# A change to a kernel

A Trainium2 kernel in raw Bass. Each change is traced through the code before it is run; then its result is given, and at the end why.

## The inputs

From the reference program:

~~~python
kernel_name = 'mk_sandwich_d1_jaxref_r8_8b87e7'
~~~

The reference program's inputs, by name, type and shape:

~~~text
L0_attn_hidden_states: float32 [2, 512, 512]
L0_attn_Wq_a: float32 [512, 192]
L0_attn_q_a_ln_w: float32 [192]
L0_attn_Wq_b: float32 [192, 6144]
L0_attn_Wkv_a: float32 [512, 128]
L0_attn_kv_a_ln_w: float32 [64]
L0_attn_Wkv_b: float32 [64, 8192]
L0_attn_Wo: float32 [4096, 512]
L0_ffn_w1q: float32 [1376, 128]
L0_ffn_a1: float32 [2, 512]
L0_ffn_b1: float32 [1376, 2]
L0_ffn_w3q: float32 [1376, 128]
L0_ffn_a3: float32 [2, 512]
L0_ffn_b3: float32 [1376, 2]
L0_ffn_w2q: float32 [512, 344]
L0_ffn_a2: float32 [2, 1376]
L0_ffn_b2: float32 [512, 2]
~~~

## The kernel

This version passes the check below. Parts that the changes do not touch are left out, as marked.

~~~python
import concourse.bass as bass
from concourse import mybir
import numpy as np
F32 = mybir.dt.float32
F32R = mybir.dt.float32r
ALU = mybir.AluOpType
ACT = mybir.ActivationFunctionType
AX = mybir.AxisListType
P = 128
BATCH, SEQ, D = 2, 512, 512
TOK = BATCH * SEQ
TB = TOK // P
QB = SEQ // P
DC = D // P
H, PAIRS = 32, 16
RQ, RKV = 192, 64
NOPE, ROPE, VD = 128, 64, 128
HR = ROPE // 2
LAT = RQ + RKV + ROPE
SCALE = float(NOPE + ROPE) ** -0.5
LN_EPS, RMS_EPS = 1e-5, 1e-6
BIG = 3.0e38
XB = 5
GATE, UP = (5, 6, 0), (7, 2, 1)
YB = (4, 5, 6)
TQ = (XB, 4)
UNITS = 2 * QB
RING = (0, 1, 2, 0, 1, 2, 0, 1, 2, 0, 1, 2, 0, 1, 2, 1)
BACK = [next(d for d in range(1, 17) if RING[k - d] == RING[k]) for k in range(16)]
PU = BATCH * UNITS
WARM = 18
EARLY = {4: ((0, 7, 0),), 5: ((1, 7, 1),), 6: ((2, 7, 2),), 7: ((3, 7, 3), (4, 6, 0)), 10: ((5, 2, 0),)}
NE = 6
WHIGH = PAIRS - 2
HID, RANK = 1376, 2
FOLD = 4
W2C = HID // FOLD
RT = (W2C + P - 1) // P
RROWS = [min(P, W2C - P * r) for r in range(RT)]
SQA_COLS = 2 * 2 * P + 2 * RKV
SQ_COLS = SQA_COLS + 2 * 2 * ROPE
WT0 = 3
SV_COLS = 2 * RKV + 2 * D
LORA_SCALE = 0.5
HALVES = (slice(0, D // 2), slice(D // 2, D))
CST_BYTES = 4 * (3 * SEQ + 8)
class Semaphores(dict):
    __getattr__ = dict.__getitem__
class Map:
    def __init__(self, nc, start, end):
        self.nc, self.at, self.end = nc, start, end
    def take(self, name, shape, dt=F32):
        t = self.nc.alloc_sbuf_tensor_at(name, shape, dt, offset=self.at)
        self.at += (4 * int(np.prod(shape[1:])) + 31) // 32 * 32
        assert self.at <= self.end, (name, self.at, self.end)
        return t
def build(nc, x_d, wa_d, lnw_d, cst_d, kcs_d, sq_d, sv_d, w13_d, bs_d, a13_d, a2_d, w2_d, b2_d, out_d):
    rinv_d = nc.dram_tensor("rinv_scratch", [2, 2, QB, P], F32, kind="Internal").ap()
    wvo_d = nc.dram_tensor("wvo_scratch", [PAIRS, P, D], F32, kind="Internal").ap()
# ... lines 60 to 79 left out
    w2 = att.take("w2", [P, 2, P], F32R)
    kt_hi = att.take("kt_hi", [P, TOK], F32R)
    kt_lo = att.take("kt_lo", [P, TOK], F32R)
    kvn = att.take("kvn", [P, TB, P])
    sv_at = att.at
    sv = att.take("sv", [P, SV_COLS])
    qt_hi = att.take("qt_hi", [P, BATCH, 2, SEQ], F32R)
    qt_lo = att.take("qt_lo", [P, BATCH, 2, SEQ], F32R)
    small = att.take("small", [P, 64])
    qrot = att.take("qrot", [P, 2, SEQ])
    qswp = att.take("qswp", [P, 2, SEQ])
    ss = att.take("ss", [P, 3, SEQ])
    pr = att.take("pr", [P, 4, SEQ])
    rsb = att.take("rsb", [P, 2, SEQ])
    att.at += 32
    pt = att.take("pt", [P, 2, 2, QB, SEQ])
    r16 = qswp[0:4 * QB, 0, 0:P]
    sve = Map(nc, att.at - 4 * 4 * QB * SEQ, att.at).take("sve", [P, NE, SV_COLS])
    pair = Map(nc, att.at + 4 * BATCH * P, att.at + 4 * (BATCH * P + 2 * D + QB * SEQ))
    vs = pair.take("vs", [P, D])
    early = [pr[:, j, :] for j in range(4)] + [ss[:, 2, :], vs[:, :]]
    negmax = small[:, 0:8]
    rsum = small[:, 8:40]
    rinv = small[:, 40:56]
    fir = Map(nc, start + 4 * P + 32 + CST_BYTES, late)
    xa = fir.take("xa", [P, TB, D])
    xn = fir.take("xn", [P, TB, D])
    xt_hi = fir.take("xt_hi", [P, 4, DC, P], F32R)
    xt_lo = fir.take("xt_lo", [P, 4, DC, P], F32R)
    qn = fir.take("qn", [P, TB, 2 * P])
    fi2 = Map(nc, att.at, top)
    kt1 = fi2.take("kt1", [P, BATCH, P])
    wa = fi2.take("wa", [P, DC, LAT])
    wa_hi = fi2.take("wa_hi", [P, DC, LAT], F32R)
    wa_lo = fi2.take("wa_lo", [P, DC, LAT], F32R)
    lnw = fi2.take("lnw", [P, RQ + RKV])
    kcs = fi2.take("kcs", [P, QB, 2, ROPE])
    kra = fir.take("kra", [P, TB, ROPE])
    krb = fir.take("krb", [P, TB, ROPE])
    sqj = fir.take("sqj", [P, 2, RQ])
    st1 = fi2.take("st1", [P, TB, 16])
    wt = fi2.take("wt", [P, 2 * P])
    sqa1 = fi2.take("sqa1", [P, SQA_COLS])
    sqa = (sqa0, sqa1)
# ... lines 124 to 162 left out
    wd = ff3.take("wd", [P, RT, D])
    wd_hi = ff3.take("wd_hi", [P, RT, D], F32R)
    wd_lo = ff3.take("wd_lo", [P, RT, D], F32R)
    z2 = ff3.take("z2", [P, 2, D])
    yo = ff3.take("yo", [P, 2, D])
    st3 = ff3.take("st3", [P, 2, 16])
    st4 = ff3.take("st4", [P, 2, 6])
    bank = [nc.alloc_psum_tensor(f"bank{i}", [P, 512], F32) for i in range(8)]
    def weight(q, part):
        if q in (6, 7):
            return wv2[:, q - 6, part, :]
        return wv[:, (13, 12, 11, 10, 9, 8, None, None, 3, 2, 1, 0, 7, 6, 5, 4)[q], part, :]
    def absorbed(w):
        return bank[6 if isinstance(w, int) and w == 0 else XB]
    def sums(p):
        return rsum[:, 4 * QB * (p % 2):4 * QB * (p % 2 + 1)]
    def sum_of(p, k):
        return sums(p)[:, UNITS + k:UNITS + k + 1] if k < UNITS else sums(p + 1)[:, k - UNITS:k - UNITS + 1]
    def o_bank(b):
        return bank[4] if b else bank[XB]
    def y_bank(t, j=0):
        return bank[UP[0] if j else YB[t % 3]]
    def product(t):
        return t % 2 if t else 6
    def sems(phase, words):
        return Semaphores((n, nc.alloc_semaphore(f"{phase}_{n}")) for n in words.split())
    f = sems("first", """eps_set table_set stats_made_raw ident_zero ident_made wa_in lnw_in cst_in kcs_in stats_made std_made rstd_made xn_made
        x_turned xt_hi_made xt_split wa_hi_made wa_split lat_made squares_summed std_rms_made rstd_rms_made
        q_scaled q_doubled qn_made krot_parts kvn_made kt1_made qk_turned qk_hi_made qk_split""")
    rope = lambda k: sqr[:, :].rearrange("p (k h n) -> p k h n", k=2, h=2)[:, k]
    sve_in = [nc.alloc_semaphore(f"sve_in{j}") for j in range(NE)]
    early_out = [nc.alloc_semaphore(f"early_out{j}") for j in range(NE)]
    x_in = [nc.alloc_semaphore(f"x_in{t}") for t in range(TB)]
    a = sems("attention", """sqa_in0 sqa_in1 sqr_in sv_in wt_made wt_moved wq_made wq_hi_made wq_split rope_hi_made rope_lo_made rope_split q_made q_rotated pe_added qt_hi_made qt_split
        s_made s_masked exp_made p_turned p_moved o_made rinv_made r_made r_moved r_out r_in o_scaled
        wvo_made wvo_moved wvo_out""")
    c = sems("projection", """xn2_made wv_in0 wv_in1 wv_in2 wv_copied wv_hi_made wv_split o_hi_made o_split o_used x1_first x1_in w13_in bs_in a13_in
        dve_step std1_made z_made std2_made half_made fold_made dots_raw dots_made lt_zero y_turned xt2_moved lp_hi_made lp_split""")
    g = sems("forward", """wd_in b2_in a2_in w_hi_made w_split xf_hi_made xf_split bs_hi_made bs_split bs_fixed wd_hi_made wd_split
        gate_made up_made silu_made gu_made la_made fold_added fs_hi_made fs_split l2_hi_made l2_split
        b2_hi_made b2_lo_made b2_split y_made moments_raw moments_made std_made rstd_made shift_made z_made out_made
# ... lines 204 to 207 left out
    with block:
        @block.sync
        def _(sp):
# ... lines 211 to 221 left out
            sp.dma_start(sqa1[:, :], sq_d[1][:, 0:SQA_COLS]).then_inc(a.sqa_in1, 16)
            for j in range(NE):
                sp.dma_start(sve[:, j, :], sv_d[j]).then_inc(sve_in[j], 16)
            sp.dma_start(sv[:, :], sv_d[NE]).then_inc(a.sv_in, 16)
            def send_r(p):
                n = 1 if p == PAIRS else 2
                sp.wait_ge(a.r_moved, p + 1)
                sp.dma_start(rinv_d[0:n].rearrange("s h i q -> (s h i) q"), r16[0:n * UNITS]).then_inc(a.r_out, 16)
                sp.wait_ge(a.r_out, 16 * (p + 1))
                for h in range(2):
                    sp.dma_start(rsb[RKV * h:RKV * (h + 1), 0:n, :],
                                 rinv_d[0:n, h].rearrange("s i q -> s (i q)").unsqueeze(0).to_broadcast([RKV, n, SEQ]))\
                      .then_inc(a.r_in, 16)
            def load_rope(w):
                sp.wait_ge(a.rope_split, w)
                sp.dma_start(sqr[:, :], sq_d[w][:, SQA_COLS:]).then_inc(a.sqr_in, 16)
            def load_factors(w):
                if w - 2 < WT0:
                    sp.wait_ge(a.wq_made, w - 1)
                else:
                    sp.wait_ge(a.wt_made, w - 2 - WT0 + 1)
                sp.dma_start(sqa[w % 2][:, :], sq_d[w][:, 0:SQA_COLS]).then_inc((a.sqa_in0, a.sqa_in1)[w % 2], 16)
            def load_sv(p):
                sp.wait_ge(a.wvo_made, p)
                sp.dma_start(sv[:, :], sv_d[p]).then_inc(a.sv_in, 16)
            def store_wvo(p):
                sp.wait_ge(a.wvo_moved, p + 1)
                sp.dma_start(wvo_d[p], vs[:, :]).then_inc(a.wvo_out, 16)
            for j in range(NE):
                if j == 2:
                    load_rope(1)
                    load_factors(2)
                sp.wait_ge(a.wvo_moved, j + 1)
                sp.dma_start(wvo_d[j], early[j]).then_inc(early_out[j], 16)
            for p in range(PAIRS - 1):
                if p + 2 < PAIRS:
                    load_rope(p + 2)
                if p + 3 < PAIRS:
                    load_factors(p + 3)
                send_r(p)
                if p + NE + 1 < PAIRS:
                    load_sv(p + NE + 1)
                if p + NE < PAIRS:
                    store_wvo(p + NE)
            sp.wait_ge(a.q_made, 4 * PAIRS)
            for k in range(PAIRS // 2):
                if k == 3:
                    send_r(PAIRS - 1)
                if k >= 3:
                    sp.wait_ge(c.wv_split, 2 * (k - 2))
                if k == PAIRS // 2 - 1:
                    sp.wait_ge(a.wvo_out, 16 * (PAIRS - NE))
                    for out in early_out:
                        sp.wait_ge(out, 16)
                sp.dma_start(wv_raw[:, k % 3, :, :], wvo_d[2 * k:2 * k + 2].rearrange("a p n -> p a n"))\
                  .then_inc((c.wv_in0, c.wv_in1, c.wv_in2)[k % 3], 16)
            send_r(PAIRS)
            sp.wait_ge(a.o_made, 2 * PAIRS)
            sp.dma_start(x1[:, 0:2, :], xb[0:2].rearrange("t p d -> p t d")).then_inc(c.x1_first, 16)
            sp.wait_ge(c.wv_split, PAIRS)
# ... lines 282 to 300 left out
        def _(pool):
# ... lines 302 to 309 left out
            def add_rotated(gi, h):
                pool.wait_ge(a.q_rotated, gi + 1)
                nc.gpsimd.tensor_tensor(qrot[RKV:P, h, :], qrot[RKV:P, h, :], qswp[RKV:P, h, :], ALU.add)\
                  .then_inc(a.pe_added, 1)
            def query_lo(gi, b, h, added):
                pool.wait_ge(a.pe_added, added)
                pool.wait_ge(a.qt_hi_made, gi + 1)
                nc.gpsimd.tensor_tensor(qt_lo[:, b, h, P:SEQ], qrot[:, h, P:SEQ], qt_hi[:, b, h, P:SEQ].bitcast(F32), ALU.subtract)\
                  .then_inc(a.qt_split, 1)
            def rope_lo(w):
                pool.wait_ge(a.rope_hi_made, w + 1)
                nc.gpsimd.tensor_tensor(w1_lo[:, :, RKV:P], rope(0), w1_hi[:, :, RKV:P].bitcast(F32), ALU.subtract)\
                  .then_inc(a.rope_lo_made, 1)
                pool.wait_ge(a.rope_lo_made, w + 1)
                nc.gpsimd.tensor_tensor(w2[64:P, :, RKV:P], rope(1)[64:P], w2[64:P, :, RKV:P].bitcast(F32), ALU.subtract)\
                  .then_inc(a.rope_split, 1)
                pool.wait_ge(a.rope_split, w + 1)
            def body(p, last=False):
                for b in (1,) if last else (1, 0):
                    for h in range(2):
                        gi = 4 * p + (2 if b else 4) + h
                        pool.wait_ge(a.qt_split, gi)
                        add_rotated(gi, h)
                        if b and h == 0 and not last:
                            pool.wait_ge(a.pe_added, gi + 1)
                            rope_lo(p + 1)
                        query_lo(gi, b, h, gi + 1)
# ... lines 337 to 376 left out
                        q = (r + 1) % RT
                        pool.wait_ge(g.wd_hi_made, 1)
                        nc.gpsimd.tensor_tensor(wd_lo[:, q, :], wd[:, q, :], wd_hi[:, q, :].bitcast(F32), ALU.subtract)\
                          .then_inc(g.wd_split, 1)
        @block.scalar
        def _(act):
            def lat_view(t):
                return bank[2 + t % 2]
            def weights_hi(w, first=False):
                act.wait_ge(a.wq_made, w + 1)
                act.wait_ge(a.sqr_in, 16 * (w + 1))
                if not first:
                    act.wait_ge(a.q_made, 4 * w)
                pv = absorbed(w)[:, 0:4 * RKV].rearrange("p (k h n) -> p k h n", k=2, h=2)
                nc.scalar.activation(w1_hi[:, :, RKV:P], rope(0), ACT.Copy)
                nc.scalar.activation(w2[:, :, RKV:P], rope(1), ACT.Copy).then_inc(a.rope_hi_made, 1)
                nc.scalar.activation(w1_hi[:, :, 0:RKV], pv[:, 0], ACT.Copy)
                nc.scalar.activation(w2[:, :, 0:RKV], pv[:, 1], ACT.Copy).then_inc(a.wq_hi_made, 1)
            def move_factors(w):
                act.wait_ge(a.wt_made, w - WT0 + 1)
                nc.scalar.activation(wt[:, :], bank[6][:, 0:2 * P], ACT.Copy).then_inc(a.wt_moved, 1)
            def query_hi(gi, b, h, s_done=None):
                act.wait_ge(a.pe_added, gi + 1)
                if s_done is not None:
                    act.wait_ge(a.s_made, s_done)
                nc.scalar.activation(qt_hi[:, b, h, P:SEQ], qrot[:, h, P:SEQ], ACT.Copy).then_inc(a.qt_hi_made, 1)
            def exponent(U, k, s_first=False, old=None):
                n = P * (k % QB + 1)
                act.wait_ge(a.s_masked, U + 1)
                if not s_first:
                    act.wait_ge(a.p_turned, U - 3)
                if old is not None:
                    act.wait_ge(a.rinv_made, old)
                nc.scalar.activation(pr[:, k % 4, 0:n], ss[:, RING[k], 0:n], ACT.Exp, bias=negmax[:, k % 8:k % 8 + 1],
                                     scale=-1.0, accum_out=sum_of(U // PU, k)).then_inc(a.exp_made, 1)
            def move_p(U, k, old=None):
                i, h, b = k % QB, k // QB % 2, k // UNITS
                act.wait_ge(a.p_turned, U + 1)
                if old is not None:
                    act.wait_ge(a.o_made, old)
                nc.scalar.activation(pt[:, b, h, 0:i + 1, i * P:(i + 1) * P],
                                     bank[2 + k % 2][:, 0:(i + 1) * P].rearrange("p (j q) -> p j q", q=P),
                                     ACT.Copy).then_inc(a.p_moved, 1)
            def move_r(p):
                n = UNITS if p == PAIRS else 2 * UNITS
                act.wait_ge(a.r_made, p + 1)
                if p < PAIRS:
                    act.wait_ge(a.p_turned, PU * p + UNITS + 1)
                if p:
                    act.wait_ge(a.o_scaled, 2 * p - 1)
                nc.scalar.activation(r16[0:n], bank[2][0:n, 3 * P:], ACT.Copy).then_inc(a.r_moved, 1)
            def split_weights(q):
                act.wait_ge((c.wv_in0, c.wv_in1, c.wv_in2)[q // 2 % 3], 16 * (q // 6 + 1))
                nc.scalar.activation(weight(q, 0), wv_raw[:, q // 2 % 3, q % 2, :], ACT.Copy)\
                  .then_inc(c.wv_hi_made, 1)
            def split_output(t, hh):
                if t:
                    act.wait_ge(c.o_used, 2 * t + hh - 1)
                if hh:
                    act.wait_ge(a.o_scaled, 2 * PAIRS - (1 if t < QB else 0))
                nc.scalar.activation(o_s[:, hh, 0, :, :], ot[:, t, 8 * hh:8 * hh + 8, :], ACT.Copy)\
                  .then_inc(c.o_hi_made, 1)
            def lora_hi(u):
                act.wait_ge(c.y_turned, u + 1)
                nc.scalar.activation(lx[:, u * P:(u + 1) * P], bank[4][:, 0:P], ACT.Copy,
                                     scale=cst[:, 3 * SEQ:3 * SEQ + 1]).then_inc(c.lp_hi_made, 1)
            def second_deviation(u):
                act.wait_ge(c.dve_step, 9 * u + 7)
                nc.scalar.activation(st2[:, 8:9], st2[:, 7:8], ACT.Sqrt, bias=eps_ln).then_inc(c.std2_made, 1)
            def normalise_sum(u):
                act.wait_ge(c.dve_step, 9 * u + 9)
                if u:
                    act.wait_ge(c.dots_made, u)
                    act.wait_ge(c.fold_made, u)
                nc.scalar.activation(xn2[:, :], x1[:, u, :], ACT.Identity, scale=st2[:, 11:12],
                                     bias=st2[:, 12:13]).then_inc(c.xn2_made, 1)
            def move_turned(u):
                act.wait_ge(c.y_turned, u + 1)
                nc.scalar.activation(xft[:, u * P:(u + 1) * P], bank[4][:, P:2 * P], ACT.Copy).then_inc(c.xt2_moved, 1)
            def body(p, first=False, last=False):
                for k in range(PU):
                    if last and k == 6:
                        split_output(0, 0)
                    if last and k in (13, 14):
                        split_weights(k - 7)
                    if k == UNITS:
                        move_r(p)
                    move_p(PU * p + k, k, 2 * p - 1 + k // UNITS if k % UNITS == 0 and not first else None)
                    n = k + 2
                    if n < PU:
                        exponent(PU * p + n, n, first and n < 4, p if n == UNITS and not first else None)
                    elif not last:
                        exponent(PU * p + n, n - PU, False, p if n == PU and not first else None)
                    if k == (2 if first else 1) and not last:
                        weights_hi(p + 1)
                    if k == 2 and WT0 <= p + 2 < PAIRS:
                        move_factors(p + 2)
                    if k in ((2, 4) if first else (1, 4)):
                        h = k // 4
                        query_hi(4 * p + 2 + h, 1, h, None if first else PU * (p - 1) + UNITS + QB * (h + 1))
                    if k in (9, 12) and not last:
                        h = k // 12
                        query_hi(4 * p + 4 + h, 0, h, PU * p + QB * (h + 1))
                    if k == 10 and p + NE < PAIRS:
                        act.wait_ge(a.wvo_made, p + NE + 1)
                        if first:
                            act.wait_ge(early_out[NE - 1], 16)
                        else:
                            act.wait_ge(a.wvo_out, 16 * p)
                        nc.scalar.activation(vs[:, :], bank[6][:, :], ACT.Copy).then_inc(a.wvo_moved, 1)
            act.wait_ge(f.eps_set, 1)
            nc.scalar.activation(eps[:, 2:3], eps_ln, ACT.Sqrt).then_inc(f.table_set, 1)
            def deviation(t):
                act.wait_ge(f.stats_made, t + 1)
                nc.scalar.activation(st1[:, t, 8:9], st1[:, t, 7:8], ACT.Sqrt, bias=eps_ln).then_inc(f.std_made, 1)
            def move_early(t):
                for j, b, _ in EARLY[t]:
                    act.wait_ge(a.wvo_made, j + 1)
                    nc.scalar.activation(early[j], bank[b][:, :], ACT.Copy).then_inc(a.wvo_moved, 1)
            def turned_hi(u):
                act.wait_ge(f.x_turned, u + 1)
                if u >= 4:
                    act.wait_ge(f.lat_made, u - 3)
                nc.scalar.activation(xt_hi[:, u % 4, :, :], bank[u % 2][:, :].rearrange("p (c n) -> p c n", c=DC),
                                     ACT.Copy).then_inc(f.xt_hi_made, 1)
            deviation(0)
            for t in range(TB + 4):
# ... lines 504 to 517 left out
                if 0 <= t - 4 < TB:
# ... lines 519 to 521 left out
                    if u % QB == 0:
                        nc.scalar.activation(kt1[:, u // QB, :], tq[:, 2 * P:3 * P], ACT.Copy).then_inc(f.kt1_made, 1)
                    nc.scalar.activation(ql_hi[:, :, u * P:(u + 1) * P],
                                         tq[:, 0:2 * P].rearrange("p (c n) -> p c n", c=2), ACT.Copy)
                    nc.scalar.activation(kt_hi[:, u * P:(u + 1) * P], tq[:, 2 * P:3 * P], ACT.Copy)\
                      .then_inc(f.qk_hi_made, 1)
                if t == 0:
                    act.wait_ge(f.wa_in, 16)
                    for k in range(DC):
                        if k == 2:
                            turned_hi(0)
                        nc.scalar.activation(wa_hi[:, k, :], wa[:, k, :], ACT.Copy).then_inc(f.wa_hi_made, 1)
                if t + 1 < TB:
                    deviation(t + 1)
# ... lines 536 to 561 left out
            for t in range(TB + 1):
# ... lines 563 to 583 left out
                if t in (3, 4):
                    nc.scalar.activation(w13_hi[:, t - 3, :], w13[:, t - 3, :], ACT.Copy).then_inc(g.w_hi_made, 1)
                if t == 2:
                    act.wait_ge(c.o_split, 2)
                    act.wait_ge(c.bs_in, 16)
                    nc.scalar.activation(bs_s[:, :], bs[:, :], ACT.Copy, scale=cst[:, 3 * SEQ + 5:3 * SEQ + 6]).then_inc(g.bs_hi_made, 1)
                if t == 3:
                    act.wait_ge(g.b2_in, 16)
                    nc.scalar.activation(b2_s[:, :], b2[:, :], ACT.Copy).then_inc(g.b2_hi_made, 1)
                if t == 5:
                    act.wait_ge(c.o_split, 10)
                    act.wait_ge(c.xt2_moved, QB)
                    nc.scalar.activation(xf_hi[:, 0:SEQ], xft[:, 0:SEQ], ACT.Copy).then_inc(g.xf_hi_made, 1)
            def down_hi(hf, r):
                n = RROWS[r]
                act.wait_ge(g.fold_added, 3 * (3 * hf + r + 1))
                nc.scalar.activation(fs_hi[0:n, hf, r, :], fs[0:n, hf, r, :], ACT.Copy).then_inc(g.fs_hi_made, 1)
            def lora_down_hi(hf):
                act.wait_ge(g.la_made, RT * (hf + 1))
                nc.scalar.activation(l2[:, hf, :], bank[3][:, :], ACT.Copy, scale=LORA_SCALE).then_inc(g.l2_hi_made, 1)
            for hf in range(2):
                for n in range(12):
# ... lines 606 to 618 left out
                    if G == 9:
                        move_turned(TB - 1)
                        lora_hi(TB - 1)
                        act.wait_ge(c.xt2_moved, TB)
                        nc.scalar.activation(xf_hi[:, SEQ:TOK], xft[:, SEQ:TOK], ACT.Copy).then_inc(g.xf_hi_made, 1)
                    if G == 12:
                        act.wait_ge(g.wd_in, 16)
                        nc.scalar.activation(wd_hi[:, :, :], wd[:, :, :], ACT.Copy).then_inc(g.wd_hi_made, 1)
                    if n in (7, 11):
                        down_hi(hf, n // FOLD - 1)
# ... lines 629 to 643 left out
        def _(dve):
            def weights_lo(w):
                dve.wait_ge(a.wq_hi_made, w + 1)
                pv = absorbed(w)[:, 0:4 * RKV].rearrange("p (k h n) -> p k h n", k=2, h=2)
                nc.vector.tensor_tensor(w1_lo[:, :, 0:RKV], pv[:, 0], w1_hi[:, :, 0:RKV].bitcast(F32), ALU.subtract)
                nc.vector.tensor_tensor(w2[64:P, :, 0:RKV], pv[64:P, 1], w2[64:P, :, 0:RKV].bitcast(F32), ALU.subtract)\
                  .then_inc(a.wq_split, 1)
            def rotate_swapped(gi, h, first=False):
                dve.wait_ge(a.q_made, gi + 1)
                if not first:
                    dve.wait_ge(a.pe_added, gi - 1)
                G = bank[6 + h]
                nc.vector.tensor_tensor(qswp[64:96, h, :], G[96:128, :], sin1[96:128, :], ALU.mult)
                nc.vector.tensor_tensor(qswp[96:128, h, :], G[64:96, :], sin1[64:96, :], ALU.mult)
            def rotate_own(gi, h, first=False):
                if not first:
                    dve.wait_ge(a.qt_split, gi - 1)
                    dve.wait_ge(a.s_made, QB * (gi - 2) + 1)
                nc.vector.tensor_tensor(qrot[:, h, :], bank[6 + h][:, :], cos1, ALU.mult).then_inc(a.q_rotated, 1)
            def mask_and_max(U, k, first=False):
                n = P * (k % QB + 1)
                dve.wait_ge(a.s_made, U + 1)
                if BACK[k] == 2 and not first:
                    dve.wait_ge(a.exp_made, U - 1)
                nc.vector.tensor_tensor_reduce(out=ss[:, RING[k], 0:n], in0=bank[k % 2][:, 0:n], in1=mask[:, SEQ - n:SEQ],
                                               scale=-SCALE, scalar=3.4e38, op0=ALU.add, op1=ALU.min,
                                               accum_out=negmax[:, k % 8:k % 8 + 1]).then_inc(a.s_masked, 1)
            def invert(p):
                n = UNITS if p == PAIRS else 2 * UNITS
                dve.wait_ge(a.exp_made, PU * p + n - UNITS if p < PAIRS else PU * PAIRS)
                if p:
                    dve.wait_ge(a.r_made, p)
                nc.vector.reciprocal(rinv[:, 0:n], sums(p)[:, 0:n]).then_inc(a.rinv_made, 1)
            def scale_o(p, b):
                dve.wait_ge(a.r_in, 32 * (p + b + 1))
                dve.wait_ge(a.o_made, 2 * p + b + 1)
                nc.vector.tensor_tensor(ot[:, b * QB:(b + 1) * QB, p, :],
                                        o_bank(b)[:, :].rearrange("p (t n) -> p t n", t=QB),
                                        rsb[:, 1 - b, :].rearrange("p (t n) -> p t n", t=QB), ALU.mult).then_inc(a.o_scaled, 1)
            def split_weights(q):
                raw = wv_raw[:, q // 2 % 3, q % 2, :]
                if q < 6:
                    dve.wait_ge((c.wv_in0, c.wv_in1, c.wv_in2)[q // 2], 16)
                    nc.vector.tensor_copy(weight(q, 0), raw).then_inc(c.wv_copied, 1)
                    dve.wait_ge(c.wv_copied, q + 1)
                else:
                    dve.wait_ge(c.wv_hi_made, q - 5)
                nc.vector.tensor_tensor(weight(q, 1), raw, weight(q, 0).bitcast(F32), ALU.subtract)\
                  .then_inc(c.wv_split, 1)
            def split_output(t, hh):
                dve.wait_ge(c.o_hi_made, 2 * t + hh + 1)
                nc.vector.tensor_tensor(o_s[:, hh, 1, :, :], ot[:, t, 8 * hh:8 * hh + 8, :],
                                        o_s[:, hh, 0, :, :].bitcast(F32), ALU.subtract).then_inc(c.o_split, 1)
            def lora_lo(u):
                dve.wait_ge(c.lp_hi_made, u + 1)
                nc.vector.scalar_tensor_tensor(lx[:, u * P:(u + 1) * P], bank[4][:, 0:P], cst[:, 3 * SEQ + 1:3 * SEQ + 2],
                                               lx[:, u * P:(u + 1) * P].bitcast(F32), ALU.mult, ALU.add)\
                  .then_inc(c.lp_split, 1)
            def body(p, first=False, last=False):
                for k in range(PU):
                    n = k + 2
                    if n < PU or not last:
                        mask_and_max(PU * p + n, n % PU)
                    if k == 7:
                        invert(p)
# ... lines 709 to 712 left out
                    if last and k >= 8:
                        split_weights(k - 8)
                    b, r, gi = (1, k, 4 * p + 2) if k < UNITS else (0, k - UNITS, 4 * p + 4)
                    if k < UNITS or not last:
                        if first and k in (1, 2):
                            rotate_swapped(gi + k - 1, k - 1)
# ... lines 719 to 733 left out
                    if k == (13 if first else 14):
                        scale_o(p, 0)
            nc.vector.memset(sums(0)[:, 0:UNITS], 1.0)
            nc.vector.memset(eps_ln, LN_EPS)
            nc.vector.memset(eps_rms, RMS_EPS).then_inc(f.eps_set, 1)
            def moments(t):
                dve.wait_ge(x_in[t], 16)
                nc.vector.bn_stats(st1[:, t, 0:6], xa[:, t, :]).then_inc(f.stats_made_raw, 1)
                dve.wait_ge(f.stats_made_raw, t + 1)
                nc.vector.bn_aggr(st1[:, t, 6:8], st1[:, t, 0:6]).then_inc(f.stats_made, 1)
            def normalise(t):
                dve.wait_ge(f.std_made, t + 1)
                nc.vector.reciprocal(st1[:, t, 9:10], st1[:, t, 8:9]).then_inc(f.rstd_made, 1)
                dve.wait_ge(f.rstd_made, t + 1)
                nc.vector.tensor_scalar(xn[:, t, :], xa[:, t, :], st1[:, t, 6:7], st1[:, t, 9:10],
                                        ALU.subtract, ALU.mult).then_inc(f.xn_made, 1)
            def turned_lo(u):
                dve.wait_ge(f.xt_hi_made, u + 1)
                nc.vector.tensor_tensor(xt_lo[:, u % 4, :, :], bank[u % 2][:, :].rearrange("p (c n) -> p c n", c=DC),
                                        xt_hi[:, u % 4, :, :].bitcast(F32), ALU.subtract).then_inc(f.xt_split, 1)
# ... lines 754 to 812 left out
            def step(ins, sem):
                steps[0] += 1
                ins.then_inc(sem, 1)
                dve.wait_ge(sem, steps[0])
            def statistics(st, src, sem):
                step(nc.vector.bn_stats(st[:, 0:6], src), sem)
                step(nc.vector.bn_aggr(st[:, 6:8], st[:, 0:6]), sem)
            def second_scale(u):
                dve.wait_ge(c.std2_made, u + 1)
                step(nc.vector.reciprocal(st2[:, 11:12], st2[:, 8:9]), c.dve_step)
                step(nc.vector.tensor_scalar(st2[:, 12:13], st2[:, 6:7], st2[:, 11:12], -1.0, ALU.mult, ALU.mult),
                     c.dve_step)
            def fold_sum(u):
                dve.wait_ge(c.xn2_made, u + 1)
                if u >= 2:
                    dve.wait_ge(c.y_turned, u - 1)
                nc.vector.tensor_reduce(fold[:, u % 2, :], xn2[:, :].rearrange("p (c n) -> p n c", c=DC), AX.X, ALU.add)\
                  .then_inc(c.fold_made, 1)
# ... lines 831 to 847 left out
            def split_gate(n):
                r, k = n // FOLD, n % FOLD
                cols = slice(k * W2C + r * P, k * W2C + r * P + RROWS[r])
                dve.wait_ge(g.w_hi_made, 2)
                nc.vector.tensor_tensor(w13_lo[:, :, cols], w13[:, :, cols], w13_hi[:, :, cols].bitcast(F32),
                                        ALU.subtract).then_inc(g.w_split, 1)
# ... lines 854 to 858 left out
            for t in range(TB + 1):
# ... lines 860 to 893 left out
                if t == 4:
# ... lines 895 to 898 left out
                    dve.wait_ge(g.b2_lo_made, 1)
                    nc.vector.tensor_scalar(b2_s[:, :], b2[:, :], cst[:, 3 * SEQ + 4:3 * SEQ + 5], None, ALU.mult)\
                      .then_inc(g.b2_split, 1)
                if t == 3:
# ... lines 903 to 909 left out
            def down_lo(hf, r):
                n = RROWS[r]
                dve.wait_ge(g.fs_hi_made, 3 * hf + r + 1)
                nc.vector.tensor_tensor(fs_lo[0:n, hf, r, :], fs[0:n, hf, r, :], fs_hi[0:n, hf, r, :].bitcast(F32),
                                        ALU.subtract).then_inc(g.fs_split, 1)
            def lora_down_lo(hf):
                dve.wait_ge(g.l2_hi_made, hf + 1)
                nc.vector.scalar_tensor_tensor(l2[:, hf, :], bank[3][:, :], cst[:, 3 * SEQ + 2:3 * SEQ + 3],
                                               l2[:, hf, :].bitcast(F32), ALU.mult, ALU.subtract).then_inc(g.l2_split, 1)
# ... lines 919 to 954 left out
            def add_sum(u, j=0):
                cols = HALVES[j] if u == TB - 1 else slice(0, D)
                if j == 0:
                    dve.wait_ge(g.z_made, u + 1)
                if u >= 2:
                    dve.wait_ge((g.out_sent0, g.out_sent1)[u % 2], 16 * (u // 2))
                nc.vector.tensor_tensor(yo[:, u % 2, cols], x1[:, u, cols], z2[:, u % 2, cols], ALU.add)\
                  .then_inc(g.out_made, 1)
# ... lines 963 to 986 left out
            add_sum(TB - 1, 1)
            add_sum(TB - 1, 0)
        @block.tensor
        def _(pe):
            def three(out, w_hi, w_lo, x_hi, x_lo, start, stop):
                nc.tensor.matmul(out, w_hi, x_hi, start=start, stop=False)
                nc.tensor.matmul(out, w_hi, x_lo, start=False, stop=False)
                return nc.tensor.matmul(out, w_lo, x_hi, start=False, stop=stop)
            def absorb_query(w):
                factors = sqa[w % 2]
                pe.wait_ge((a.sqa_in0, a.sqa_in1)[w % 2], 16 * (w // 2 + 1))
                for k in range(2):
                    for h in range(2):
                        last = nc.tensor.matmul(absorbed(w)[:, (2 * k + h) * RKV:(2 * k + h + 1) * RKV],
                                                factors[:, (2 * h + k) * P:(2 * h + k + 1) * P],
                                                factors[:, 4 * P + h * RKV:4 * P + (h + 1) * RKV], start=True, stop=True)
                last.then_inc(a.wq_made, 1)
            def multiply_factors(w):
                factors = sqa[w % 2]
                pe.wait_ge((a.sqa_in0, a.sqa_in1)[w % 2], 16 * (w // 2 + 1))
                pe.wait_ge(a.q_rotated, 4 * w - 5)
                for h in range(2):
                    last = nc.tensor.matmul(bank[6][RKV * h:RKV * (h + 1), 0:2 * P],
                                            factors[:, 4 * P + h * RKV:4 * P + (h + 1) * RKV],
                                            factors[:, 2 * h * P:2 * (h + 1) * P], start=True, stop=True)
                last.then_inc(a.wt_made, 1)
            def turn_factors(w):
                pe.wait_ge(a.wt_moved, w - WT0 + 1)
                nc.tensor.transpose(absorbed(w)[:, 0:P], wt[:, 0:P], ident[:, :])
                nc.tensor.transpose(absorbed(w)[:, P:2 * P], wt[:, P:2 * P], ident[:, :]).then_inc(a.wq_made, 1)
            def query(gi, b, h, w=None, first=False):
                if w is not None:
                    pe.wait_ge(a.wq_split, w + 1)
                    pe.wait_ge(a.rope_split, w + 1)
                if not first:
                    pe.wait_ge(a.q_rotated, gi - 1)
                out, tok = bank[6 + h][:, :], slice(b * SEQ, (b + 1) * SEQ)
                three(out, w1_hi[:, h, :], w1_lo[:, h, :], ql_hi[:, 0, tok], ql_lo[:, 0, tok], True, False)
                nc.tensor.matmul(out, w2[:, h, :], ql_hi[:, 1, tok], start=False, stop=False)
                nc.tensor.matmul(out, w2[:, h, :], ql_lo[:, 1, tok], start=False, stop=True).then_inc(a.q_made, 1)
            def scores(U, k, gi, first=False):
                i, h, b = k % QB, k // QB % 2, k // UNITS
                if i == 0:
                    pe.wait_ge(a.pe_added, gi + 1)
                    if U in (0, UNITS):
                        pe.wait_ge(f.kt1_made, b + 1)
                if i == 1:
# ... lines 1034 to 1036 left out
                if i == 0:
                    nc.tensor.matmul(bank[k % 2][:, 0:P], qrot[:, h, 0:P], kt1[:, b, :], start=True, stop=True)\
                      .then_inc(a.s_made, 1)
                    return
                keys = slice(b * SEQ, b * SEQ + (i + 1) * P)
                three(bank[k % 2][:, 0:(i + 1) * P], qt_hi[:, b, h, i * P:(i + 1) * P], qt_lo[:, b, h, i * P:(i + 1) * P],
                      kt_hi[:, keys], kt_lo[:, keys], True, True).then_inc(a.s_made, 1)
            def turn_p(U, k, first=False, r=None):
                pe.wait_ge(a.exp_made, U + 1)
                if not first:
                    pe.wait_ge(a.p_moved, U - 1)
                if r is not None:
                    turn_r(r)
                for j in range(k % QB + 1):
                    last = nc.tensor.transpose(bank[2 + k % 2][:, j * P:(j + 1) * P], pr[:, k % 4, j * P:(j + 1) * P],
                                               ident[:, :])
                last.then_inc(a.p_turned, 1)
            def output(p, b):
                pe.wait_ge(a.p_moved, UNITS * (2 * p + b + 1))
                if p:
                    pe.wait_ge(a.o_scaled, 2 * p + b - 1)
                for j in range(QB):
                    for h in range(2):
                        last = nc.tensor.matmul(o_bank(b)[RKV * h:RKV * (h + 1), j * P:SEQ], kvn[:, QB * b + j, 0:RKV],
                                                pt[:, b, h][:, j, j * P:SEQ], start=(j == 0), stop=(j == QB - 1),
                                                skip_group_check=True)
                last.then_inc(a.o_made, 1)
            def turn_r(p):
                n = UNITS if p == PAIRS else 2 * UNITS
                pe.wait_ge(a.rinv_made, p + 1)
                nc.tensor.transpose(bank[2][0:n, 3 * P:], rinv[:, 0:n], ident[:, :]).then_inc(a.r_made, 1)
            def absorb_output(j, b=XB, w=sv):
                pe.wait_ge(a.sv_in if j >= NE else sve_in[j], 16 * (j - NE + 1) if j >= NE else 16)
                for h in range(2):
                    last = nc.tensor.matmul(bank[b][RKV * h:RKV * (h + 1), :], w[:, h * RKV:(h + 1) * RKV],
                                            w[:, 2 * RKV + h * D:2 * RKV + (h + 1) * D], start=True, stop=True)
                last.then_inc(a.wvo_made, 1)
            def absorb_early(t):
                for j, b, moved in EARLY[t]:
                    if moved:
                        pe.wait_ge(a.wvo_moved, moved)
                    if b == 6:
                        pe.wait_ge(a.wq_split, 1)
                    if b == 2:
                        pe.wait_ge(f.qn_made, TB - 1)
                    absorb_output(j, b, sve[:, j, :])
            def project(t, hh, ks=range(PAIRS // 2)):
                pe.wait_ge(c.o_split, 2 * t + hh + 1)
                if t >= 2 and hh == 0:
                    pe.wait_ge(c.z_made, t - 1)
                for k in ks:
                    q = 8 * hh + k
                    if t == 0:
                        pe.wait_ge(c.wv_split, q + 1)
                    last = three(bank[product(t)][:, :], o_s[:, hh, 0, k, :], o_s[:, hh, 1, k, :],
                                 weight(q, 0), weight(q, 1), q == 0, q == PAIRS - 1)
                if PAIRS // 2 - 1 in ks:
                    last.then_inc(c.o_used, 1)
            def body(p, first=False, last=False):
                for k in range(PU):
                    n = k + 2
                    if n < PU:
                        scores(PU * p + n, n, 4 * p + n // QB)
                    elif not last:
                        scores(PU * p + n, n - PU, 4 * p + 4)
                    if k == 0 and not last:
                        if first:
                            pe.wait_ge(f.qk_split, TB - 1)
                        else:
                            pe.wait_ge(a.o_scaled, 2 * p - 1)
                        if p + 1 < WT0:
                            absorb_query(p + 1)
                        else:
                            turn_factors(p + 1)
                    if k == 2 and not first:
                        if p + 2 < PAIRS:
                            multiply_factors(p + 2)
                        output(p - 1, 1)
                    if k == 5 and WT0 <= p + 2 < PAIRS:
                        pe.wait_ge(a.wt_moved, p + 2 - WT0 + 1)
                    if k in (5, 7) and not last:
                        query(4 * p + 4 + k // 7, 0, k // 7, p + 1)
                    if k == 10:
                        if p + NE < PAIRS:
                            pe.wait_ge(a.q_rotated, 4 * p + 5)
                            absorb_output(p + NE, 6)
                        if not last:
                            pe.wait_ge(a.wq_split, p + 2)
                        output(p, 0)
                    if last and k in (11, 12, 13, 14, 15):
                        project(0, 0, {11: (0,), 12: (1,), 13: (2,), 14: (3, 4), 15: (5,)}[k])
                    if k == 13 and p + NE < PAIRS:
                        pe.wait_ge(a.wvo_moved, p + NE + 1)
                    if k in (13, 15) and not last:
                        query(4 * p + 6 + k // 15, 1, k // 15)
                    if first and k == 0:
                        pe.wait_ge(a.wvo_moved, NE)
                    turn_p(PU * p + k, k, first and k < 2, p if k == UNITS else None)
                    if first and k < 2:
                        if k == 0:
                            pe.wait_ge(f.qk_split, TB)
                        query(2 + k, 1, k)
            def latents(u):
                pe.wait_ge(f.xt_split, u + 1)
                if u >= 2:
                    pe.wait_ge(f.qn_made, u - 1)
                for k in range(DC):
                    if u == 0:
                        pe.wait_ge(f.wa_split, k + 1)
                    last = three(bank[2 + u % 2][:, 0:LAT], xt_hi[:, u % 4, k, :], xt_lo[:, u % 4, k, :],
                                 wa_hi[:, k, :], wa_lo[:, k, :], k == 0, k == DC - 1)
                last.then_inc(f.lat_made, 1)
            pe.wait_ge(f.ident_made, 1)
            for _ in range(WARM):
                nc.tensor.transpose(bank[7][:, 0:P], ident[:, :], ident[:, :])
            for t in range(TB + 4):
                if 0 <= t - 1 < TB:
# ... lines 1154 to 1157 left out
                    for k in range(DC):
                        last = nc.tensor.transpose(bank[u % 2][:, k * P:(k + 1) * P], xn[:, u, k * P:(k + 1) * P],
                                                   ident[:, :])
                    last.then_inc(f.x_turned, 1)
                if 0 <= t - 4 < TB:
# ... lines 1163 to 1167 left out
                    if u >= 2:
                        pe.wait_ge(f.qk_split, u - 1)
                    nc.tensor.transpose(tq[:, 0:P], qn[:, u, 0:P], ident[:, :])
                    nc.tensor.transpose(tq[:, P:2 * P], qn[:, u, P:2 * P], ident[:, :])
                    nc.tensor.transpose(tq[:, 2 * P:3 * P], kvn[:, u, :], ident[:, :]).then_inc(f.qk_turned, 1)
                if t == TB:
                    pe.wait_ge(f.qk_split, QB)
                    pe.wait_ge(a.wvo_moved, NE - 1)
                    for h in range(2):
                        query(h, 0, h, 0 if h == 0 else None, first=True)
                if t == 1 or 1 <= t - 2 < TB:
                    latents(max(t - 2, 0))
# ... lines 1180 to 1190 left out
            body(PAIRS - 1, last=True)
            output(PAIRS - 1, 1)
            def turn_y(u):
                pe.wait_ge(c.fold_made, u + 1)
                pe.wait_ge(c.dots_made, u + 1)
                if u:
                    pe.wait_ge(c.xt2_moved, u)
                    pe.wait_ge(c.lp_split, u)
                nc.tensor.transpose(bank[4][:, P:2 * P], fold[:, u % 2, :], ident[:, :])
                nc.tensor.transpose(bank[4][:, 0:P], lt[:, u % 2, :, :].rearrange("p g n -> p (g n)"), ident[:, :]).then_inc(c.y_turned, 1)
            turn_r(PAIRS)
            pe.wait_ge(a.s_masked, PU * PAIRS)
            project(0, 0, (6, 7))
            project(0, 1)
# ... lines 1205 to 1210 left out
            def hidden(which, G):
                n, tok = G % 12, slice(G // 12 * SEQ, (G // 12 + 1) * SEQ)
                j = n % FOLD * W2C + n // FOLD * P
                return bank[(GATE, UP)[which][G % 3]][0:RROWS[n // FOLD], :], slice(j, j + RROWS[n // FOLD]), tok
            def gate_or_up(which, G):
                out, cols, tok = hidden(which, G)
                three(out, w13_hi[:, which, cols], w13_lo[:, which, cols], xf_hi[:, tok], xf_lo[:, tok], True, False)
            def low_rank(G):
                for j in range(4):
                    out, cols, tok = hidden(j % 2, G + j // 2)
                    nc.tensor.matmul(out, bs_s[32 * j:32 * j + 32, cols], lx[32 * j:32 * j + 32, tok], start=False, stop=True,
                                     tile_position=(32 * j, 0)).then_inc((g.gate_made, g.up_made)[j % 2], 1)
            def lora_down(hf, r):
# ... lines 1224 to 1228 left out
                for k in range(FOLD):
                    last = nc.tensor.matmul(bank[3][32 * k:32 * k + 32, :], a2[0:rows, r, k, :], gu[0:rows, (G + k) % 8, :],
                                            start=(r == 0), stop=(r == RT - 1), tile_position=(0, 32 * k),
                                            skip_group_check=True)
# ... lines 1233 to 1236 left out
            for hf in range(2):
                for n in range(12):
                    G = 12 * hf + n
# ... lines 1240 to 1264 left out
            for t in range(TB):
# ... lines 1266 to 1274 left out
                for j, cols in enumerate(HALVES if t == TB - 1 else (slice(0, D),)):
                    for r in range(RT):
                        n = RROWS[r]
                        three(y_bank(t, j)[:, cols], fs_hi[0:n, hf, r, q:q + P], fs_lo[0:n, hf, r, q:q + P],
                              wd_hi[0:n, r, cols], wd_lo[0:n, r, cols], r == 0, False)
                    nc.tensor.matmul(y_bank(t, j)[:, cols], l2[:, hf, q:q + P], b2_s[:, cols], start=False, stop=True)\
                      .then_inc(g.y_made, 1)
def kernel(**inputs):
    import concourse.bacc as bacc
    from concourse.bass_utils import run_bass_kernel_spmd
    I = {k.removeprefix("L0_"): np.asarray(v) for k, v in inputs.items()}
# ... lines 1286 to 1288 left out
    def put(shape, *parts):
        a = np.zeros(shape, f32)
        for at, v in parts:
            a[at] = v
        return a
    wkv_a = np.concatenate([I["attn_Wkv_a"][:, :RKV], I["attn_Wkv_a"][:, RKV:][:, evens_odds]], 1)
    wa = np.concatenate([I["attn_Wq_a"], wkv_a], 1).reshape(DC, P, LAT).transpose(1, 0, 2)
# ... lines 1296 to 1299 left out
    cst = np.zeros((P, 3 * SEQ + 8), f32)
    cst[:, SEQ - P:SEQ] = np.where(np.arange(P)[None, :] > np.arange(P)[:, None], f32(-BIG), f32(0))
    cst[:64, SEQ:2 * SEQ] = 1
    cst[64:, SEQ:2 * SEQ] = np.concatenate([cos.T, cos.T])
# ... lines 1304 to 1330 left out
    a2r = I["ffn_a2"].reshape(RANK, FOLD, W2C)
    a2 = put((P, RT, FOLD, 32), *[((slice(0, RROWS[r]), r, slice(None), slice(g * RANK, (g + 1) * RANK)),
                                   a2r[:, :, r * P:r * P + RROWS[r]].transpose(2, 1, 0)) for r in range(RT)
                                  for g in range(3)])
# ... lines 1335 to 1340 left out
    args = [nc.dram_tensor(k, v.shape, F32, kind="ExternalInput").ap() for k, v in arrays.items()]
    out = nc.dram_tensor("out", x.shape, F32, kind="ExternalOutput").ap()
    build(nc, *args, out)
    r = run_bass_kernel_spmd(nc, [arrays], core_ids=[0])
    return r.results[0]["out"]
~~~

## The check

Each version is built for the chip and then run in the instruction-level simulator with its race detector on. The run must end, and the outputs must be finite and agree with the reference within bounds. A version can fail by a data race, a semaphore race, a deadlock, NaN or inf, wrong values, a read of memory that it has not written, or a refusal by the build. The simulator fills memory that was never written with NaN and refuses most reads of bytes that still belong to an earlier tile.

## Change 1, to the kernel above

~~~diff
--- before.py
+++ after.py
@@ -97,6 +97,7 @@
     sve = Map(nc, att.at - 4 * 4 * QB * SEQ, att.at).take("sve", [P, NE, SV_COLS])
     pair = Map(nc, att.at + 4 * BATCH * P, att.at + 4 * (BATCH * P + 2 * D + QB * SEQ))
     vs = pair.take("vs", [P, D])
+    pt_even = pair.take("pt_even", [P, QB, SEQ])
     early = [pr[:, j, :] for j in range(4)] + [ss[:, 2, :], vs[:, :]]
     negmax = small[:, 0:8]
     rsum = small[:, 8:40]
@@ -180,6 +181,8 @@
         return sums(p)[:, UNITS + k:UNITS + k + 1] if k < UNITS else sums(p + 1)[:, k - UNITS:k - UNITS + 1]
     def o_bank(b):
         return bank[4] if b else bank[XB]
+    def turned(p, b, h):
+        return pt_even if b and h == 0 and p % 2 == 0 else pt[:, b, h]
     def y_bank(t, j=0):
         return bank[UP[0] if j else YB[t % 3]]
     def product(t):
@@ -256,9 +259,9 @@
             for p in range(PAIRS - 1):
                 if p + 2 < PAIRS:
                     load_rope(p + 2)
+                send_r(p)
                 if p + 3 < PAIRS:
                     load_factors(p + 3)
-                send_r(p)
                 if p + NE + 1 < PAIRS:
                     load_sv(p + NE + 1)
                 if p + NE < PAIRS:
@@ -394,7 +397,7 @@
                 nc.scalar.activation(w2[:, :, 0:RKV], pv[:, 1], ACT.Copy).then_inc(a.wq_hi_made, 1)
             def move_factors(w):
                 act.wait_ge(a.wt_made, w - WT0 + 1)
-                nc.scalar.activation(wt[:, :], bank[6][:, 0:2 * P], ACT.Copy).then_inc(a.wt_moved, 1)
+                nc.scalar.activation(wt[:, :], bank[7][:, 0:2 * P], ACT.Copy).then_inc(a.wt_moved, 1)
             def query_hi(gi, b, h, s_done=None):
                 act.wait_ge(a.pe_added, gi + 1)
                 if s_done is not None:
@@ -414,7 +417,7 @@
                 act.wait_ge(a.p_turned, U + 1)
                 if old is not None:
                     act.wait_ge(a.o_made, old)
-                nc.scalar.activation(pt[:, b, h, 0:i + 1, i * P:(i + 1) * P],
+                nc.scalar.activation(turned(U // PU, b, h)[:, 0:i + 1, i * P:(i + 1) * P],
                                      bank[2 + k % 2][:, 0:(i + 1) * P].rearrange("p (j q) -> p j q", q=P),
                                      ACT.Copy).then_inc(a.p_moved, 1)
             def move_r(p):
@@ -469,7 +472,7 @@
                         exponent(PU * p + n, n - PU, False, p if n == PU and not first else None)
                     if k == (2 if first else 1) and not last:
                         weights_hi(p + 1)
-                    if k == 2 and WT0 <= p + 2 < PAIRS:
+                    if k == 11 and WT0 <= p + 2 < PAIRS:
                         move_factors(p + 2)
                     if k in ((2, 4) if first else (1, 4)):
                         h = k // 4
@@ -477,7 +480,7 @@
                     if k in (9, 12) and not last:
                         h = k // 12
                         query_hi(4 * p + 4 + h, 0, h, PU * p + QB * (h + 1))
-                    if k == 10 and p + NE < PAIRS:
+                    if k == 11 and p + NE < PAIRS:
                         act.wait_ge(a.wvo_made, p + NE + 1)
                         if first:
                             act.wait_ge(early_out[NE - 1], 16)
@@ -1004,9 +1007,9 @@
             def multiply_factors(w):
                 factors = sqa[w % 2]
                 pe.wait_ge((a.sqa_in0, a.sqa_in1)[w % 2], 16 * (w // 2 + 1))
-                pe.wait_ge(a.q_rotated, 4 * w - 5)
+                pe.wait_ge(a.q_rotated, 4 * (w - 2) + 6)
                 for h in range(2):
-                    last = nc.tensor.matmul(bank[6][RKV * h:RKV * (h + 1), 0:2 * P],
+                    last = nc.tensor.matmul(bank[7][RKV * h:RKV * (h + 1), 0:2 * P],
                                             factors[:, 4 * P + h * RKV:4 * P + (h + 1) * RKV],
                                             factors[:, 2 * h * P:2 * (h + 1) * P], start=True, stop=True)
                 last.then_inc(a.wt_made, 1)
@@ -1058,7 +1061,7 @@
                 for j in range(QB):
                     for h in range(2):
                         last = nc.tensor.matmul(o_bank(b)[RKV * h:RKV * (h + 1), j * P:SEQ], kvn[:, QB * b + j, 0:RKV],
-                                                pt[:, b, h][:, j, j * P:SEQ], start=(j == 0), stop=(j == QB - 1),
+                                                turned(p, b, h)[:, j, j * P:SEQ], start=(j == 0), stop=(j == QB - 1),
                                                 skip_group_check=True)
                 last.then_inc(a.o_made, 1)
             def turn_r(p):
@@ -1108,18 +1111,18 @@
                             absorb_query(p + 1)
                         else:
                             turn_factors(p + 1)
-                    if k == 2 and not first:
-                        if p + 2 < PAIRS:
-                            multiply_factors(p + 2)
+                    if last and k == 2:
                         output(p - 1, 1)
-                    if k == 5 and WT0 <= p + 2 < PAIRS:
-                        pe.wait_ge(a.wt_moved, p + 2 - WT0 + 1)
                     if k in (5, 7) and not last:
                         query(4 * p + 4 + k // 7, 0, k // 7, p + 1)
-                    if k == 10:
+                    if k == 11:
                         if p + NE < PAIRS:
                             pe.wait_ge(a.q_rotated, 4 * p + 5)
                             absorb_output(p + NE, 6)
+                        if WT0 <= p + 2 < PAIRS:
+                            multiply_factors(p + 2)
+                        if not first and not last:
+                            output(p - 1, 1)
                         if not last:
                             pe.wait_ge(a.wq_split, p + 2)
                         output(p, 0)
@@ -1127,6 +1130,8 @@
                         project(0, 0, {11: (0,), 12: (1,), 13: (2,), 14: (3, 4), 15: (5,)}[k])
                     if k == 13 and p + NE < PAIRS:
                         pe.wait_ge(a.wvo_moved, p + NE + 1)
+                    if k == 15 and WT0 <= p + 2 < PAIRS:
+                        pe.wait_ge(a.wt_moved, p + 2 - WT0 + 1)
                     if k in (13, 15) and not last:
                         query(4 * p + 6 + k // 15, 1, k // 15)
                     if first and k == 0:
~~~

### Trace

1. The hunks in order.
- `pt_even = pair.take(...)`: a new SBUF tile of [P, 4, 512] fp32 after `vs`.
- `turned(p, b, h)`: selects `pt_even` for b=1, h=0 and even p, otherwise `pt[:, b, h]`.
- Sync loop: `send_r(p)` moves ahead of `load_factors(p + 3)`; semaphores `r_moved`, `r_out`, `r_in`, `sqa_in0/1`.
- `move_factors` reads bank 7 instead of bank 6.
- `move_p` writes through `turned(U // PU, b, h)`.
- ScalarE body: `move_factors` goes from k == 2 to k == 11; the `vs` copy from k == 10 to k == 11.
- `multiply_factors`: `q_rotated` threshold 4w-5 becomes 4(w-2)+6; output goes to bank 7.
- `output` reads through `turned(p, b, h)`.
- PE body: `multiply_factors` and `output(p - 1, 1)` go from k == 2 to k == 11 (for `last`, `output` stays at k == 2); the k == 5 wait on `wt_moved` goes to k == 15; `absorb_output` and `output(p, 0)` go from k == 10 to k == 11.

2. Space of `pt_even`. The `pair` map holds 4·(2·512 + 4·512) = 12288 bytes. `vs` takes 2048 and `pt_even` 8192, so 10240 fits and the assertion holds. From `att.at`, `kt1` covers 0 to 1024, `wa` 1024 to 6144 and `wa_hi` 6144 to 11264. `pt_even` covers 3072 to 11264, over the tails of `wa` and `wa_hi`. Does a first-phase reader remain? The first write is `move_p` at body 0, k=8, after `p_turned` of 9. PE issues that transpose after all of `latents`, whose `f.wa_split` waits follow the GpSimd reads of `wa`. The skill's TensorE page says matmuls complete in program order, so this overlap closes.

3. Initialised bytes of `pt_even`. `move_p` writes rows 0..i at columns iP..(i+1)P for i = 0..3. `output` reads row j from jP to SEQ, which is rows j at columns i ≥ j. Every read block is written, under the same `turned` choice: writer index `U // PU` equals the pair p that the reader passes. Closed.

4. Bank 7 for the factors. `query(gi, b, h)` writes `bank[6 + h]`. At p=1, w=3, the threshold is 4·1+6 = 10, which is after the rotations of gi 8 and 9, the queries issued at k 5 and 7. Bank 7 is therefore free for `multiply_factors(3)`. Bank 6 for `absorb_output(7, 6)` needs `q_rotated` ≥ 9, gi 8. The next bank-7 query is at k == 15, h=1, and now sits behind `pe.wait_ge(a.wt_moved, 1)`. The bank-6 query at k=13 sits behind `wvo_moved` ≥ 8. Closed on paper.

5. Sync order. In trip p=0, `send_r(0)` waits `r_moved` ≥ 1, which comes from ScalarE at body 0, k == 8. `load_factors(3)` then waits `wq_made` ≥ 2, from `absorb_query(1)` at body 0, k=0. Its consumer is `multiply_factors(3)` in body 1, so the later load does not block its own wait.

6. Body 0, ScalarE against PE at k=11. PE issues `absorb_output(6, 6)`, `output(0, 0)`, then `turn_p(11, 11)`. ScalarE's k=11 trip runs `move_p(11)`, which waits `p_turned` ≥ 12, then `exponent(13)`, then the `vs` copy, which waits `wvo_made` ≥ 7. PE needs the `vs` copy only at k == 13 (`wvo_moved` ≥ 7). No cycle arises here. After body 0, `o_made` stands at 1 (from `output(0, 0)`).

7. Body 1, the moved `output(0, 1)`. Does anything between k=2 and k=11 need it earlier? ScalarE's call is untouched by the diff:
`move_p(PU * p + k, k, 2 * p - 1 + k // UNITS if k % UNITS == 0 and not first else None)`.
With `old` set it executes `act.wait_ge(a.o_made, old)`. At p=1, k=0: `old` = 1, met by `output(0, 0)`. At p=1, k=8: `old` = 2·1 - 1 + 1 = 2. The second increment of `o_made` is the last matmul of `output(0, 1)`, now under `if k == 11` with `if not first and not last`.

8. Can PE reach k=11 of body 1 without ScalarE passing k=8? PE runs `turn_p(PU * p + k, k, ...)` at the end of each trip, with `pe.wait_ge(a.p_moved, U - 1)`.
- k=8: U=24, needs `p_moved` ≥ 23. Body 0 gives 16 and body 1's k=0..7 give 8 more, 24 in all: met.
- k=9: U=25, needs 24: met.
- k=10: U=26, needs 25. The 25th increment is `move_p(24, 8, 2)`, which ScalarE holds at `o_made` ≥ 2.
PE's queue is in order at this point, and the k=11 block stands after the k=10 `turn_p`. So PE waits for `p_moved` ≥ 25, ScalarE waits for `o_made` ≥ 2, and each is the other's only source.

9. Could the hidden lines supply another `output(0, 1)`? Lines 1180 to 1190 before `body(PAIRS - 1, last=True)` are unseen. The previous code issued exactly one `output(p - 1, 1)` per pair, at k == 2, with `output(PAIRS - 1, 1)` after the last body. `output` itself waits `o_scaled` ≥ 2p+b-1, and the counts 2p+b+1 in `scale_o` fit that one-per-half sequence. Another call would break those counts in the passing version. The printed lines thus give `o_made` = 1 when ScalarE asks for 2.

10. Does the double buffer loosen the wait? `turned` makes the k=8 to k=11 writes at p=1 go to `pt[:, 1, 0]` instead of `pt_even`, so the data would no longer conflict with `output(0, 1)`. The wait is a plain semaphore threshold, though, and still sits at k=8. The data independence does not release it.

11. Anything met earlier? The hidden DVE lines 719 to 733 hold part of the body, including where `scale_o(p - 1, 1)` stands. That call would wait `o_made` ≥ 2p and could stop DVE sooner in body 1, which would lead to the same standstill. Before body 1 nothing traced above is unordered: the wa overlap, the bank 7 use and the sync reorder all closed.

12. Weighing. The cycle in steps 7 and 8 is certain on every schedule, since both engines take their instructions in order and no other printed line increments `o_made` or `p_moved`. It is met in the second pair, before any of the moved `multiply_factors` work runs. The forecast is that the run stops with PE on `p_moved` ≥ 25 and ScalarE on `o_made` ≥ 2: a deadlock.

Verdict before the run: it deadlocks (chance of passing: 3 in 100).

### Result

The version deadlocked.

~~~text
DeadlockException: Deadlock detected!
simulate(): machine quiescent with 11 timeline(s) still parked — deadlock:
  Core 0: PE waits for ACT, ACT waits for PE.
  Core 0: PE is stuck at I-5784 (EventSemaphore, just before kernel.py:1054): attention_exp_made (Sem170) is 26 and must be >= 27. ACT I-1334 (Activation, kernel.py:413) would add 1, but comes 2 instructions after I-1331, where ACT is stuck; 229 more instructions would add to it.
  Core 0: ACT is stuck at I-1331 (Activation, kernel.py:420): attention_o_made (Sem173) is 1 and must be >= 2. PE I-5809 (Matmult, kernel.py:1063) would add 1, but comes 21 instructions after I-5784, where PE is stuck; 30 more instructions would add to it.
  Core 0: DVE is stuck at I-3534 (CustomDveAnt, kernel.py:671): attention_s_made (Sem168) is 29 and must be >= 30. PE I-5792 (Matmult, kernel.py:997) would add 1, but comes 7 instructions after I-5784, where PE is stuck; 226 more instructions would add to it.
  Core 0: PL is stuck at I-526 (TensorTensor
~~~

## Trying a fix

Steps 7 and 8 found this fault. ACT's I-1331 is `move_p(24, 8, 2)`, holding `attention_o_made` at 1 of 2. PE holds one wait earlier in the k=10 `turn_p` than forecast: `attention_exp_made` 26 of 27. A repair must delay the guard until h=1 reuses `pt[:, 1, 1]`.

~~~diff
--- before.py
+++ after.py
@@ -465,5 +465,5 @@
                     if k == UNITS:
                         move_r(p)
-                    move_p(PU * p + k, k, 2 * p - 1 + k // UNITS if k % UNITS == 0 and not first else None)
+                    move_p(PU * p + k, k, 2 * p - 1 + k // UNITS if k in (0, UNITS + QB) and not first else None)
                     n = k + 2
                     if n < PU:
~~~

At k=8 the tile was last read by `output(p - 2, 1)`, covered by the k=0 wait for 2p-1. At k=12 the wait for 2p guards `pt[:, 1, 1]`, and `p_turned` already places PE past k=11. The risks rest on left-out lines: the DVE trip of the second rotation, the place of `scale_o(p - 1, 1)`, and projection tiles that may overlap `pt_even`. A pass is likelier than not. Chance of passing: 72 in 100.

The patched version passed the check.

The pass confirms that moving the guard from k=8 to k=12 breaks the cycle, and that the left-out lines raise no deadlock or race with the later factor work and `pt_even`. It proves no hunk alone, and the patched version was not run on a chip. The patch cures the fault. It gives up nothing of the change and adds no order: at k=8 the wait for 2p-1 from k=0 already covers the tile's last readers. The forecast named its guesses at left-out lines. Its sentence that a repair "must delay the guard until h=1 reuses `pt[:, 1, 1]`" is too strict: k=12 is the first trip that writes that tile, but the `p_turned` wait of the same `move_p` already stands behind `output(p - 1, 1)` in PE's order, so the guard there is not needed for order, and putting `output(p - 1, 1)` back at k=2 would also end this cycle.

## Why change 1 failed

The deciding rule comes from the code: a threshold wait may not stand before its only increment in a cross-engine cycle, whether or not the data still conflict. Before the change, `output(p - 1, 1)` under `k == 2` stood ahead of the transposes that feed ScalarE's k=8 trip, and this protected the wait.

The Trainium skill's hang-debugging page lists unsatisfiable semaphore waits as a cause of hangs, so a chip would hang too; not run.

The trace in hindsight. The forecast of a deadlock was right. Steps 7 and 9 hold, and so does step 8's finding that PE cannot reach k=11.

Step 8, "So PE waits for `p_moved` ≥ 25", and step 12, "PE on `p_moved` ≥ 25", are false: `turn_p` first executes `pe.wait_ge(a.exp_made, U + 1)`, so PE stops on `exp_made` ≥ 27 with the count at 26. The `p_moved` wait comes next and is also unmet, in the same call.

Step 9 rested partly on left-out lines. The message supports it: 1 done, 1 at I-5809 and 30 more make 32, two per pair.

Step 11's doubt is settled: DVE stopped on `s_made` ≥ 30, not on `o_made`.

Step 2's "the tails of `wa` and `wa_hi`" is inexact: by its own figures, 3072 to 11264 covers the tail of `wa` and the whole of `wa_hi`. Its conclusion does not change.

To carry over. When a producing block is moved later in one engine's loop, recheck every threshold wait on its semaphore in the other engines, even where double buffering has removed the data conflict. Find whether the new position stands behind work that the waiting engine has yet to issue.
